# A change to a kernel

A Trainium2 kernel in raw Bass. Each change is traced through the code before it is run; then its result is given, and at the end why.

## The inputs

The reference program's inputs, by name, type and shape:

~~~text
x: float32 [1250, 768]
src: int32 [21250]
dst: int32 [21250]
edge_type_8: int32 [21250]
L0_gnn_W1: float32 [8, 768, 768]
L0_gnn_root1: float32 [768, 768]
L0_gnn_b1: float32 [768]
L0_gnn_W2: float32 [8, 768, 768]
L0_gnn_root2: float32 [768, 768]
L0_gnn_b2: float32 [768]
~~~

## The kernel

This version passes the check below. Parts that the changes do not touch are left out, as marked.

~~~python
import math
from contextlib import ExitStack
from itertools import islice
import concourse.bass as bass
from concourse import mybir
def rgcn_residual_layernorm(nc, x, src, dst, etype, w_all, b1, b2, out):
    f32, f32r, bf16, i32 = mybir.dt.float32, mybir.dt.float32r, mybir.dt.bfloat16, mybir.dt.int32
    f16 = mybir.dt.float16
    ALU, ACT, AX = mybir.AluOpType, mybir.ActivationFunctionType, mybir.AxisListType
    N, D = x.shape
    E = src.shape[0]
    Q = w_all.shape[0]
    R = Q // 2 - 1
    P = 128
    K = D // P
    HALF = D // 2
    T = -(-N // P)
    NT = -(-N // T)
    ROWS = [min(NT, N - t * NT) for t in range(T)]
    LOG_P = P.bit_length() - 1
    EP = max(p for p in range(1, P + 1) if E % p == 0)
    EJ = E // EP
    NB = R * T
    SEG = 2 * T
    MEAN_EDGES = NT * E / N / R
    FULL = int(MEAN_EDGES // P)
    OVER = 2
    BLOCKS = FULL + OVER
    assert FULL == 2 and R == 8
    DIV_SHIFT = 17
    DIV = -(-2 ** DIV_SHIFT // NT)
    assert all(d * DIV >> DIV_SHIFT == d // NT for d in range(N)) and N * DIV < 2 ** 24
# ... lines 33 to 37 left out
    TILES = [FULL] * (R - 1) + [FULL + OVER]
# ... lines 39 to 42 left out
    NSPLIT = 4
# ... lines 44 to 47 left out
    assert PLAIN % NSPLIT == 0 and all(n * T % NRAW == 0 for n in TILES)
    STEPS = 2 * T
    BANKS = 4
# ... lines 51 to 59 left out
    assert T % 2 == 0 and STEPS % BANKS == 0 and EJ % CJ == 0 and CHUNKS < STEPS and R == 8 and T == 10
    ctx = ExitStack()
    with ctx:
        def sb(name, shape, dt=f32):
            return ctx.enter_context(nc.sbuf_tensor(name, shape, dt))
        def sem(name):
            return ctx.enter_context(nc.semaphore(name))
        y = nc.dram_tensor("y", (R * N, D), f32).ap()
        inv_table = nc.dram_tensor("inv_table", (P * NB, 1), f32).ap()
        table = nc.dram_tensor("spill_table", (P * SPILL, 2), i32).ap()
        h_high = sb("h_high", [P, K, T * P], f32r)
        h_low = sb("h_low", [P, K, T * P], f32r)
        w_high = sb("w_high", [P, 2, K, HALF], f32r)
        w_low = sb("w_low", [P, 2, K, HALF], f32r)
        w_raw = sb("w_raw", [P, K, HALF])
        y_stage = sb("y_stage", [P, BANKS, HALF])
        bias = sb("bias", [P, D])
# ... lines 77 to 80 left out
        scale = sb("scale", [P, T * BLOCKS])
# ... lines 82 to 88 left out
        inv_count = sb("inv_count", [P, NB])
        identity = sb("identity", [P, P])
        column = sb("column", [P, P], bf16)
        column_i = sb("column_i", [P, P], i32)
        before = sb("before", [P, P], bf16)
        ones = sb("ones", [P, P], bf16)
        eps = sb("eps", [P, 1])
        stats = sb("stats", [P, 2, 2, 6])
        moments = sb("moments", [P, 2, 2])
        std = sb("std", [P, 2, 2])
        shift = sb("shift", [P, 2, 1])
# ... lines 100 to 109 left out
        top = nc.sbuf_base if isinstance(nc.sbuf_base, int) else nc.sbuf_base()
        region = sb("region", [P, (T + NRAW + 2 * NSPLIT + 2) * D + 2 * max(TILES) * P])
# ... lines 112 to 114 left out
        A0, G0, X0 = 0, T * D, (T + NRAW + 2 * NSPLIT) * D
        acc = at("acc", [P, T, D], f32, A0)
        raw = at("raw", [P, NRAW, D], f32, G0)
        g_high = at("g_high", [P, NSPLIT, D], f32r, G0 + NRAW * D)
        g_low = at("g_low", [P, NSPLIT, D], f32r, G0 + (NRAW + NSPLIT) * D)
        x_rows = at("x_rows", [P, 2, D], f32, X0)
        one_hot = at("one_hot", [P, 2, max(TILES), P], f32r, X0 + 2 * D)
        key_hot = at("key_hot", [EP, 2, CJ, NB], bf16, X0 + 2 * D)
        assert 2 * CJ * NB * 2 <= 2 * max(TILES) * P * 4
        is_key = at("is_key", [EP, NB, EJ], bf16, G0)
        assert NB * EJ * 2 <= (NRAW + 2 * NSPLIT) * D * 4
# ... lines 126 to 129 left out
        assert EF + 13 * EJ <= T * D
# ... lines 131 to 143 left out
        assert 2 * CJ * P * 2 <= 2 * D * 4
        prod = ctx.enter_context(nc.psum_tensor("prod", [P, BANKS, 512], f32))
        agg = ctx.enter_context(nc.psum_tensor("agg", [P, 2, 2, 512], f32))
        def block_sums(b):
            return (agg[:, 0, 1, 0:2 * NB], agg[:, 1, 0, 0:2 * NB], agg[:, 1, 1, 0:6 * T])[b]
        spread = agg[:, 1, 1, P:P + 3 * T]
        def turned(n, hh, t):
            return agg[:, t % 2 if n == 0 else 1, hh, 0:HALF]
# ... lines 152 to 154 left out
        relu_done = sem("relu_done")
# ... lines 156 to 188 left out
        y_stored = [sem(f"y_stored{s}") for s in range(BANKS)]
# ... lines 190 to 193 left out
        tile_used = sem("tile_used")
        bucket_added = sem("bucket_added")
        residual_loaded = [sem(f"residual_loaded{t}") for t in range(T)]
        x_biased = sem("x_biased")
        var_ready = sem("var_ready")
        std_ready = sem("std_ready")
        normed = sem("normed")
# ... lines 201 to 216 left out
        def behind(g):
            return LAYER * (g // R) + BEHIND[g % R] if isinstance(g, int) else PLAIN * (g - R) + LAYER
        def tiles(g):
            return TILES[g % R] if isinstance(g, int) else FULL
        def folded(g, b):
            return scaled(g) and b == tiles(g) - 1
        def scaled(g):
            return isinstance(g, int) and g % R == R - 1
        def first_of(g, t):
            return behind(g) + tiles(g) * t
        def tile_range(g, t):
            return range(tiles(g) * t, tiles(g) * (t + 1))
        PAIRED = LAYER
        def raw_slot(g, i):
            n = behind(g) + i if isinstance(g, int) else LAYER + i
# ... lines 232 to 235 left out
        def loads_before(g, i):
            if isinstance(g, int):
                return loads_of(raw_slot(g, i), behind(g) + i)
            return (g - R) * (PLAIN // NRAW) + loads_of(raw_slot(g, i), LAYER + i)
        def freed_by(g, i):
            if not isinstance(g, int):
                return behind(g) + i - NRAW + 1
            n = behind(g) + i
            return 1 + max([m for m in range(n) if (m % NWIDE if m < PAIRED else (m - PAIRED) % NRAW) == raw_slot(g, i)],
                           default=-1)
        def raw_rows(slot):
            return raw[:, slot, :] if slot < NRAW else x_rows[:, slot - NRAW, :]
# ... lines 248 to 251 left out
        def split_slot(g, i):
            return (i + (behind(g) if isinstance(g, int) else LAYER)) % NSPLIT
# ... lines 254 to 278 left out
        def last_pair(t):
            return (agg[:, 0, :, 0:HALF], prod[:, 0:2, 0:HALF], prod[:, 2:4, 0:HALF])[t % 3]
# ... lines 281 to 292 left out
        def bank_of(s):
            return s % BANKS
        block = ctx.enter_context(nc.Block())
        @block.sync
        def _(sp):
            def load_unit(q, h):
                u = unit(q, h)
                if not (isinstance(q, int) and u == 0):
# ... lines 301 to 304 left out
                m = of[q] if isinstance(q, int) else q
                w = w_all[bass.ds(m, 1), :, h * HALF:(h + 1) * HALF].rearrange("o (k p) n -> p (o k) n", p=P)
                sp.dma_start(w_raw[:], w).then_inc(w_loaded, 16)
            def store_y(yc, r, s):
                h, t = divmod(s, T)
                sp.wait_ge(y_staged, STEPS * yc + s + 1)
                for rows in parts_of(t):
                    sp.dma_start(y[bass.ds(r * N + t * NT + rows.start, rows.stop - rows.start),
                                   h * HALF:(h + 1) * HALF],
                                 y_stage[rows, s % BANKS, :]).then_inc(y_stored[s % BANKS], 16)
            def relation(q, yc, r):
                for s in range(STEPS):
                    store_y(yc, r, s)
                    if isinstance(q, int) and q == TABLE_END and s == 3:
                        sp.wait_ge(flags_counted, 1)
                        sp.dma_start(inv_table.rearrange("(p k) o -> p (k o)", p=P), inv_count[:])\
# ... lines 321 to 325 left out
            def load_x(t):
                if t >= 2:
                    sp.wait_ge(transposed, 2 * (t - 1))
                for rows in parts_of(t):
                    sp.dma_start(x_rows[rows, t % 2, :],
                                 x[t * NT + rows.start:t * NT + rows.stop, :]).then_inc(x_loaded[t % 2], 16)
            first = w_all[R:R + 1, :, 0:HALF].rearrange("o (k p) n -> p (o k) n", p=P)
# ... lines 333 to 343 left out
            for s in range(STEPS):
# ... lines 345 to 349 left out
                if s == 10:
                    sp.dma_start(bias[:], b1.rearrange("(o n) -> o n", o=1).to_broadcast([P, D]))\
# ... lines 352 to 358 left out
            for q in range(1, ROOT1):
                relation(q, q, q)
                if q == TABLE_END:
                    sp.wait_ge(bucket_added, 2 + T)
                    sp.dma_start(bias[:], b2.rearrange("(o n) -> o n", o=1).to_broadcast([P, D]))\
# ... lines 364 to 370 left out
            for t in range(T):
                sp.wait_ge(*((normed, t + 1) if t < T - 1 else (last_normed, 1)))
                for rows in parts_of(t):
                    sp.dma_start(out[t * NT + rows.start:t * NT + rows.stop, :], acc[rows, t, :])\
# ... lines 375 to 377 left out
        def _(pool):
            steps = [0]
            def link(ins):
                steps[0] += 1
                ins.then_inc(pool_step, 1)
                pool.wait_ge(pool_step, steps[0])
# ... lines 384 to 387 left out
            pool.memset(eps[:], EPS)
# ... lines 389 to 391 left out
            link(pool.memset(identity[:], 0.0))
            pool.affine_select(out=identity[:], in_=identity[:], compare_op=ALU.not_equal, fill=1.0, base=0,
# ... lines 394 to 400 left out
            def wait_y(layer, r):
                for s in range(BANKS):
                    pool.wait_ge(y_stored[s], 16 * PARTS * (STEPS // BANKS) * (stored_before(layer, r) + 1))
            def gather_tile(g, r, t, b, written):
# ... lines 405 to 408 left out
                pool.indirect_dma_start(raw_rows(slot), None, y[0:written * N, :],
                                        bass.IndirectOffsetOnAxis(
# ... lines 411 to 413 left out
            def load_scale(i):
                pool.indirect_dma_start(scale[:, i:i + 1], None, inv_table,
                                        bass.IndirectOffsetOnAxis(
                                            ap=scale_index[:].rearrange("p t b -> p (t b)")[:, i:i + 1], axis=0),
                                        bounds_check=inv_limit, oob_is_err=False).then_inc(scale_loaded, 16)
            def gather_relation(g, r, written=R, lookups=None):
                for t in range(T):
                    for b in range(tiles(g)):
# ... lines 422 to 424 left out
            def list_spilled():
                pool.wait_ge(table_cleared, 16)
                for j in range(EJ):
                    pool.indirect_dma_start(table, bass.IndirectOffsetOnAxis(ap=position[:, j:j + 1], axis=0),
# ... lines 429 to 434 left out
            def gather_spilled(layer, g):
                pool.wait_ge(positions_ready, 1)
                n = pool.value_load(spill_n[0:1, 0:1], min_val=0, max_val=SPILL)
                with pool.If(n > 0):
                    if layer == 0:
                        list_spilled()
                    pool.wait_ge(low_ready, NRAW + first_of(g, 0))
                    wait_y(layer, R - 1)
                    with pool.Fori(0, n) as i:
                        pool.wait_ge(spill_added[layer], NB * i + 1)
                        pool.tensor_copy(spill_index[:], spilled_edges[:, bass.ds(i, 1), 0])\
# ... lines 446 to 449 left out
                        pool.indirect_dma_start(raw[:, 0, :], None, y,
                                                bass.IndirectOffsetOnAxis(ap=spill_index[:], axis=0),
# ... lines 452 to 457 left out
            link(pool.memset(x_rows[:], 0.0))
# ... lines 459 to 465 left out
            gather_spilled(0, R - 1)
            wait_y(0, R - 1)
            gather_relation(R - 1, R - 1)
            def load_residual(t):
                pool.wait_ge(transposed, 2 * T + 2 * (t + 1))
                pool.dma_start(acc[0:ROWS[t], t, :], x[t * NT:t * NT + ROWS[t], :]).then_inc(residual_loaded[t], 16)
            pool.wait_ge(bias_loaded, 32)
            for t in range(T):
                load_residual(t)
            for t in range(T):
                pool.wait_ge(residual_loaded[t], 16)
                pool.wait_ge(h_low_ready, 4 * T)
                pool.tensor_tensor(acc[:, t, :], acc[:, t, :], bias[:], ALU.add).then_inc(x_biased, 1)
            for r in range(R - 1):
                wait_y(1, r)
                gather_relation(r + R, r)
            gather_spilled(1, 2 * R - 1)
            wait_y(1, R - 1)
            gather_relation(2 * R - 1, R - 1)
        @block.scalar
        def _(act):
            def high_of_unit(q, h, steps=None):
                u = unit(q, h)
                act.wait_ge(w_loaded, 16 * (u + 1))
                if not (isinstance(q, int) and q == 0):
                    act.wait_ge(prod_done, T * (u - 1) if steps is None else steps)
                act.activation(w_high[:, h], w_raw[:], ACT.Copy).then_inc(w_high_ready, 1)
            def high_of_tile(g, i, column):
                slot = raw_slot(g, i)
                act.wait_ge(raw_loaded[slot], 16 * (loads_before(g, i) + 1))
                act.wait_ge(tile_used, behind(g) + i + 1)
                if scaled(g):
                    act.wait_ge(scale_loaded, 16 * T * BLOCKS)
                    act.activation(g_high[:, split_slot(g, i), :], raw_rows(slot), ACT.Copy, scale=scale[:, column:column + 1])\
                        .then_inc(high_ready, 1)
                else:
                    act.activation(g_high[:, split_slot(g, i), :], raw_rows(slot), ACT.Copy).then_inc(high_ready, 1)
            def bucket(g, t):
                for b, i in enumerate(tile_range(g, t)):
                    high_of_tile(g, i, tiles(g) * t + b)
            def high_of_turn(n, t):
                for hh in range(2):
                    u = 2 * T * n + 2 * t + hh
                    act.wait_ge(transposed, u + 1)
                    act.activation(h_high[:, 3 * hh:3 * hh + 3, t * P:(t + 1) * P],
                                   turned(n, hh, t).rearrange("p (k n) -> p k n", n=P), ACT.Copy)\
                        .then_inc(h_high_ready, 1)
            def relu(t):
                act.wait_ge(bucket_added, 2 + order_of(R - 1, t) + 1)
                act.activation(acc[:, t, :], acc[:, t, :], ACT.Relu).then_inc(relu_done, 1)
            def stage_y(yc, k, s, bank):
# ... lines 517 to 523 stand in the diff
                    for what, g, _, t in actions(s):
                        if what == "sum":
                            bucket(g, t)
                    stage_y(yc, STEPS * q + s, s, bank_of(s))
                    for what, turn, _, t in actions(s):
                        if what == "turn":
                            high_of_turn(turn, t)
                    if s == 1:
                        high_of_unit(q, 1)
# ... lines 533 to 536 left out
            def high_spilled(layer, g):
                act.wait_ge(positions_ready, 1)
                n = act.value_load(spill_n[0:1, 0:1], min_val=0, max_val=SPILL)
                with act.If(n > 0):
                    act.wait_ge(tile_used, NSPLIT + first_of(g, 0))
                    with act.Fori(0, n) as i:
                        act.wait_ge(spill_loaded[layer], i * 16 + 16)
                        act.activation(g_high[:, 0, :], raw[:, 0, :], ACT.Copy).then_inc(spill_high[layer], 1)
                act.end_ifs()
            act.wait_ge(first_loaded, 16)
            act.activation(w_high[:, 0, 0:K // 2], w_raw[:, 0:K // 2], ACT.Copy).then_inc(first_high, 1)
            high_of_turn(0, 0)
            act.wait_ge(w_loaded, 16)
            act.activation(w_high[:, 0, K // 2:K], w_raw[:, K // 2:K], ACT.Copy).then_inc(w_high_ready, 1)
# ... lines 551 to 553 left out
            def copy_keys(c):
# ... lines 555 to 557 left out
                act.activation(key_hot[:, c % 2], is_key[:, :, c * CJ:(c + 1) * CJ].rearrange("p k j -> p j k"), ACT.Copy)\
# ... lines 559 to 569 left out
            def finish(layer):
# ... lines 571 to 574 left out
                for t in range(T):
                    if layer == 0 and t == T - 2:
                        high_of_unit(q + 1, 0, STEPS * q + FIRST_HALF)
                    if t + 1 < T:
                        bucket(g, t + 1)
                    if layer == 0:
                        relu(t)
                        if t:
                            high_of_turn(1, t - 1)
                    else:
                        deviation(t)
                        if t + 1 < T:
                            norm(t)
            def deviation(t):
                act.wait_ge(var_ready, t + 1)
                act.activation(std[:, t % 2, 0:1], moments[:, t % 2, 1:2], ACT.Sqrt, bias=eps[:]).then_inc(std_ready, 1)
            def norm(t):
                act.wait_ge(norm_ready, t + 1)
                act.activation(acc[:, t, :], acc[:, t, :], ACT.Identity, bias=shift[:, t % 2, :],
                               scale=std[:, t % 2, 1:2]).then_inc(normed, 1)
            matrix(2, 2, after=copied_ahead(2))
            matrix(3, 3, after=copied_ahead(3))
            for q in range(TABLE_END, ROOT1 - 1):
                matrix(q, q, pair_of(q))
            matrix(ROOT1 - 1, ROOT1 - 1, one_relation(R - 2, None))
            finish(0)
            matrix(ROOT1 + 1, stored_before(1, 0), last_turns)
            with act.Fori(1, R) as r:
                matrix(r + ROOT1 + 1, stored_before(1, r), one_relation(r + R - 1, None))
            finish(1)
        @block.tensor
        def _(pe):
            def transpose_half(rows, hh, bank):
                for k in range(3):
                    c = 3 * hh + k
                    mm = pe.transpose(bank[:, k * P:(k + 1) * P], rows[:, c * P:(c + 1) * P], identity[:])
                mm.then_inc(transposed, 1)
            def product(q, h, t, to, open_ended=False):
                n = K * 3
# ... lines 614 to 620 stand in the diff
            def unit_ready(q, h):
                pe.wait_ge(w_high_ready, unit(q, h) + 1)
                pe.wait_ge(w_low_ready, unit(q, h) + 1)
            def last_step(layer, s):
                h, t = last_part(s)
                q, stored = (ROOT1, ROOT2)[layer], STEPS * R * (layer + 1)
                if t == 0:
                    unit_ready(q, h)
                    pe.wait_ge(bucket_added, 2 + order_of(layer * R + R - 2, T - 2) + 1)
                elif t < 3:
                    pe.wait_ge(y_staged, stored - BANKS + 2 * (t - 1) + h + 1)
                elif h == 0:
                    pe.wait_ge(bucket_added, 2 + order_of(layer * R + R - 1, t - 3) + 1)
                product(q, h, t, last_pair(t)[:, h, :], open_ended=True).then_inc(prod_done, 1)
            def step(q, s, free):
# ... lines 636 to 640 left out
                product(q, h, t, prod[:, bank_of(s), 0:HALF]).then_inc(prod_done, 1)
            def bucket(g, t, onto=None):
                par = t % 2
                if onto is None:
                    pe.wait_ge(bucket_added, order_of(g, t) + 1)
                to = agg[:, par, :, 0:HALF] if onto is None else onto
                pe.wait_ge(one_hot_ready, order_of(g, t) + 1)
                for b, i in enumerate(tile_range(g, t)):
                    pe.wait_ge(low_ready, NRAW + behind(g) + i + 1)
# ... lines 650 to 656 stand in the diff
                    mm.then_inc(tile_used, 1)
            def last_bucket(g, t):
                pe.wait_ge(one_hot_ready, order_of(g, t) + 1)
                for c in range(2):
# ... lines 661 to 667 stand in the diff
                            mm.then_inc(tile_used, 1)
                    if not c:
                        mm.then_inc(half_summed, 1)
            def sum_rows():
                pe.wait_ge(rows_counted, 1)
                pe.matmul(agg[:, 1, 0, 0:NB], before[0:EP, :], small_bf[0:EP, 1, :], start=True, stop=True)\
                    .then_inc(rows_summed, 1)
            def sum_overs():
                pe.wait_ge(overs_counted, 1)
                pe.matmul(agg[:, 1, 0, 0:T], before[0:EP, :], small_bf[0:EP, 1, 0:T], start=True, stop=True)\
                    .then_inc(overs_summed, 1)
            def sum_flags():
                pe.wait_ge(flags_counted, 1)
                pe.matmul(agg[:, 1, 0, 0:1], before[0:EP, :], small_bf[0:EP, 2, 0:1], start=True, stop=True)
                pe.matmul(agg[:, 1, 1, 0:1], ones[0:EP, :], small_bf[0:EP, 2, 0:1], start=True, stop=True)\
                    .then_inc(flags_summed, 1)
            def sum_spilled(layer, g):
                pe.wait_ge(positions_ready, 1)
                n = pe.value_load(spill_n[0:1, 0:1], min_val=0, max_val=SPILL)
                with pe.If(n > 0):
                    pe.wait_ge(bucket_added, 2 + order_of(g, 0))
                    with pe.Fori(0, n) as i:
                        with pe.Fori(0, NB) as key:
                            pe.wait_ge(spill_low[layer], i + 1)
                            pe.wait_ge(spill_hot[layer], i * NB + key + 1)
                            for part in (g_high, g_low):
                                for c in range(2):
                                    mm = pe.matmul(agg[:, 1, c, 0:HALF], one_hot[:, 0, 0, :],
                                                   part[:, 0, c * HALF:(c + 1) * HALF],
                                                   start=part is g_high, stop=part is g_low, skip_group_check=True)
                            mm.then_inc(spill_summed[layer], 1)
                    pe.wait_ge(spill_added[layer], NB * n + 1)
                pe.end_ifs()
            def turn(n, t):
                if n == 0:
                    pe.wait_ge(x_loaded[t % 2], 16 * PARTS * (t // 2 + 1))
                else:
                    pe.wait_ge(relu_done, t + 1)
                rows = x_rows[:, t % 2, :] if n == 0 else acc[:, t, :]
                for hh in range(2):
                    u = 2 * T * n + 2 * t + hh
                    if t >= (1 if n else 2):
                        pe.wait_ge(h_low_ready, u - (1 if n else 3))
                    elif n:
                        pe.wait_ge(bucket_added, 2 + order_of(R - 1, 0))
                    transpose_half(rows, hh, turned(n, hh, t))
            def staged(yc):
                def free(s):
                    if isinstance(yc, int) and yc == 0 and s < BANKS:
                        return []
                    return [(y_staged, STEPS * yc + s + 1 - BANKS)]
                return free
            def first_of_second(s):
                wait = [(bucket_added, 2 + order_of(R - 1, T - 3 + s // 2) + 1)] if s < BANKS else \
                    staged(stored_before(1, 0))(s)
                return wait + ([(h_low_ready, 2 * T + 2 * s + 2)] if s < T else [])
            def table_chunk(c):
                pe.wait_ge(hot_ready, c + 1)
                pe.wait_ge(keys_copied, c + 1)
                for j in range(CJ):
# ... lines 728 to 732 left out
                    mm = pe.matmul(agg[:, 0, 0, 0:NB], dst_hot[:, c % 2, j, :], key_hot[:, c % 2, j, :],
                                   start=first, stop=last)
                mm.then_inc(chunk_counted, 1)
# ... lines 736 to 758 left out
            def finish(layer):
                for s in range(STEPS):
                    last_step(layer, s)
                    for what, a, _, t in finishing(layer)(s):
                        if what == "turn":
                            turn(a, t)
                        else:
                            if (layer, t) == (1, T - 1):
                                last_bucket(a, t)
                            else:
                                bucket(a, t, last_pair(t))
# ... lines 770 to 773 left out
            pe.nop().then_inc(tile_used, NSPLIT)
            def warm(n):
                for i in range(n):
                    pe.transpose(prod[:, BANKS - 1, 0:P], identity[:], identity[:])
# ... lines 778 to 796 left out
        def _(dve):
            steps = [0]
            def link(ins):
                steps[0] += 1
                ins.then_inc(dve_step, 1)
                dve.wait_ge(dve_step, steps[0])
            def low_of_unit(u, h=None, part=slice(0, K)):
                dve.wait_ge(w_high_ready, u + 1)
                h = h if h is not None else u % 2
                ins = dve.tensor_tensor(w_low[:, h, part], w_raw[:, part], w_high[:, h, part].bitcast(f32),
                                        ALU.subtract)
                if part.stop == K:
                    ins.then_inc(w_low_ready, 1)
            def low_of_half(u, t, psum):
                k = 3 * (u % 2)
                psum = psum.rearrange("p (k n) -> p k n", n=P)
                high = h_high[:, k:k + 3, t * P:(t + 1) * P].bitcast(f32)
                low = h_low[:, k:k + 3, t * P:(t + 1) * P]
                dve.wait_ge(h_high_ready, u + 1)
                dve.tensor_tensor(low, psum, high, ALU.subtract).then_inc(h_low_ready, 1)
            def mark(g, r, t):
                par = t % 2
                if not isinstance(g, int):
                    dve.wait_ge(tile_used, NSPLIT + behind(g) + FULL * (t - 1))
                elif (g, t) != (0, 0):
                    dve.wait_ge(tile_used, NSPLIT + first_of(*one_before(g, t)))
                for b in range(tiles(g)):
                    ins = dve.tensor_scalar(one_hot[:, par, b, :], column[:],
                                            dst_local[:, bass.ds(column_of(r, t, b), 1)], None, ALU.is_equal)
                ins.then_inc(one_hot_ready, 1)
            def cut_low(g, t, first=0, stop=FULL + OVER):
                for b, i in list(enumerate(tile_range(g, t)))[first:stop]:
                    dve.wait_ge(high_ready, behind(g) + i + 1)
                    p, low = (P // 2, g_high) if folded(g, b) else (0, g_low)
                    rows, high = raw_rows(raw_slot(g, i))[p:P], g_high[p:P, split_slot(g, i), :].bitcast(f32)
                    if scaled(g):
                        at_scale = tiles(g) * t + b
                        ins = dve.scalar_tensor_tensor(low[p:P, split_slot(g, i), :], rows,
                                                       scale[p:P, at_scale:at_scale + 1], high,
                                                       ALU.mult, ALU.subtract)
                    else:
                        ins = dve.tensor_tensor(low[p:P, split_slot(g, i), :], rows, high, ALU.subtract)
                    ins.then_inc(low_ready, 1)
            def prepare(g, r, t):
# ... lines 841 to 855 stand in the diff
            def low_of_turn(n, t):
                for hh in range(2):
                    u = 2 * T * n + 2 * t + hh
                    low_of_half(u, t, turned(n, hh, t))
            def matrix(q, actions, low_at=((2, 0, K), (12, 0, K))):
                order = [a[1:] for s in range(STEPS) for a in actions(s) if a[0] == "sum"]
                ready = n = 0
                for s in range(STEPS):
                    for what, *a in actions(s):
# ... lines 865 to 877 left out
            def add_spilled(layer, g):
                n = dve.value_load(spill_n[0:1, 0:1], min_val=0, max_val=SPILL)
                def shift_and_sum(i, key):
                    dve.wait_ge(spill_shifted[layer], i * (NB + 1) + key + 1)
                    dve.tensor_scalar(one_hot[:, 0, 0, :], column[:], spill_gid[:], None,
# ... lines 883 to 887 left out
                with dve.If(n > 0):
                    dve.wait_ge(spill_listed, 16)
                    dve.wait_ge(tile_used, NSPLIT + first_of(g, 0))
                    added(g - 1, T - 1)
                    dve.nop().then_inc(spill_added[layer], 1)
                    with dve.Fori(0, n) as i:
                        dve.tensor_copy(spill_gid[:], spilled_edges[:, bass.ds(i, 1), 1])\
                            .then_inc(spill_shifted[layer], 1)
                        dve.wait_ge(spill_high[layer], i + 1)
                        dve.tensor_tensor(g_low[:, 0, :], raw[:, 0, :], g_high[:, 0, :].bitcast(f32),
                                          ALU.subtract).then_inc(spill_low[layer], 1)
                        with dve.Fori(0, R) as r:
                            for t in range(T):
                                shift_and_sum(i, r * T + t)
                                a = acc[:, t, :].rearrange("p (c n) -> p c n", c=2)
                                dve.scalar_tensor_tensor(a, agg[:, 1, :, 0:HALF],
                                                         inv_count[:, bass.ds(r * T + t, 1)], a,
                                                         ALU.mult, ALU.add).then_inc(spill_added[layer], 1)
                                dve.wait_ge(spill_added[layer], i * NB + r * T + t + 2)
                dve.end_ifs()
            for slot_x in range(2):
                dve.memset(x_rows[NT // 32 * 32:P, slot_x], 0.0).then_inc(x_cleared, 1)
            dve.wait_ge(consts_set, 1)
            link(dve.tensor_copy(column[:], column_i[:]))
            dve.tensor_copy(row_base[:], row_base_i[:])
            dve.tensor_copy(twice[:, 0:P // 2], identity[0:P // 2, 0:P // 2])
            dve.tensor_copy(twice[:, P // 2:P], identity[0:P // 2, 0:P // 2])
            link(dve.tensor_copy(slot[:], slot_i[:]))
            dve.wait_ge(first_high, 1)
# ... lines 917 to 929 left out
            link(dve.tensor_scalar(tile, dl, float(DIV), None, ALU.mult))
# ... lines 931 to 933 left out
            link(dve.scalar_tensor_tensor(key, etype_f, float(T), tile, ALU.mult, ALU.add))
# ... lines 935 to 963 left out
            link(dve.scalar_tensor_tensor(dl, tile, float(-NT), dl, ALU.mult, ALU.add))
# ... lines 965 to 979 left out
            link(dve.tensor_scalar(small[0:EP, 1, :], agg[0:EP, 1, 0, 0:NB], -1.0, None, ALU.add))
            for b in range(0, NB, SEG):
                link(dve.tensor_tensor_scan(ranks[:].rearrange("p b j -> p (b j)"),
                                            go_on[:].rearrange("p b j -> p (b j)"),
                                            is_key[:, b:b + SEG, :].rearrange("p b j -> p (b j)"),
                                            0.0, ALU.mult, ALU.add))
# ... lines 986 to 989 left out
                for c in range(SEG):
                    ins = dve.scalar_tensor_tensor(ranks[:, c, :], ranks[:, c, :], small[0:EP, 1, b + c:b + c + 1],
                                                   is_key[:, b + c, :], ALU.add, ALU.mult)
                link(ins)
# ... lines 994 to 997 left out
            link(dve.scalar_tensor_tensor(over_bf[:], tile, 1.0, spos, ALU.add, ALU.mult))
# ... lines 999 to 1002 left out
            link(dve.tensor_tensor_scan(ranks[:, 0:T, :].rearrange("p b j -> p (b j)"),
                                        go_on[:, 0:T, :].rearrange("p b j -> p (b j)"),
                                        is_over[:].rearrange("p b j -> p (b j)"), 0.0, ALU.mult, ALU.add))
            dve.wait_ge(overs_summed, 1)
            link(dve.tensor_scalar(small[0:EP, 2, 0:T], agg[0:EP, 1, 0, 0:T], -1.0, None, ALU.add))
            for c in range(T):
                ins = dve.scalar_tensor_tensor(ranks[:, c, :], ranks[:, c, :], small[0:EP, 2, c:c + 1],
                                               is_over[:, c, :], ALU.add, ALU.mult)
            link(ins)
            sum_ranks(place, T)
            low_of_unit(5)
            dve.tensor_scalar(gid, spos, -1.0, 1.0, ALU.mult, ALU.add)
            link(dve.scalar_tensor_tensor(row, rank, float(FULL * P), spos, ALU.is_ge, ALU.add))
            link(dve.tensor_tensor(gid, gid, rank, ALU.mult))
            link(dve.scalar_tensor_tensor(gid, row, float(P), gid, ALU.mult, ALU.add))
# ... lines 1018 to 1021 left out
            dve.scalar_tensor_tensor(at_slot, in_folded, float(-P), place, ALU.mult, ALU.add)
            link(dve.tensor_copy(over_bf[:], in_folded))
            plain, in_fold = over_parts
            link(dve.tensor_tensor(in_fold[:], is_over[:], over_bf[:].unsqueeze(1).to_broadcast([EP, T, EJ]), ALU.mult))
            link(dve.tensor_tensor(plain[:], is_over[:], in_fold[:], ALU.subtract))
            dve.wait_ge(transposed, 2 * T)
            for c in range(CHUNKS):
# ... lines 1029 to 1037 left out
                for n, part in enumerate(over_parts):
                    dve.tensor_tensor(keyed[:, c % 2, :, 3 * T * n:3 * T * (n + 1)].rearrange("p j (t n) -> p j t n", n=3),
                                      part[:, :, cut].rearrange("p t j -> p j t").unsqueeze(3)
                                      .to_broadcast([EP, CJ, T, 3]), values.to_broadcast([EP, CJ, T, 3]), ALU.mult)
                dve.tensor_tensor(keyed[:, c % 2, :, 6 * T:KEYED].rearrange("p j (k n) -> p j k n", n=2),
                                  is_key[:, :, cut].rearrange("p k j -> p j k").unsqueeze(3)
                                  .to_broadcast([EP, CJ, NB, 2]),
                                  values[:, :, :, 0:2].to_broadcast([EP, CJ, NB, 2]), ALU.mult)\
# ... lines 1046 to 1051 left out
            dve.scalar_tensor_tensor(row, etype_f, float(N), src_f, ALU.mult, ALU.add)
            dve.scalar_tensor_tensor(gid, key, float(P), dl, ALU.mult, ALU.add)
# ... lines 1054 to 1067 left out
            for n, (to_dst, to_index, sums) in enumerate(parts):
                if n == FULL + 1:
                    dve.wait_ge(folded_spread, 1)
                dve.tensor_scalar(to_index, sums[:, :, 0], 0.5, float(NOWHERE), ALU.is_lt, ALU.mult)
                ins = dve.tensor_scalar(to_dst, sums[:, :, 1], -1.0, None, ALU.add)
            link(ins)
            for to_dst, to_index, sums in parts:
                ins = dve.scalar_tensor_tensor(to_index, sums[:, :, 0], -1.0, to_index, ALU.add, ALU.add)
            link(ins)
            for b in range(FULL):
                dve.tensor_tensor(main(bucket_index, b), main(index_f, b), row_base[:], ALU.add)
            for b in range(OVER):
                ins = dve.scalar_tensor_tensor(over(bucket_index, b), triples[b][:, :, 2], float(N), over(index_f, b),
                                               ALU.mult, ALU.add)
            link(ins)
            dve.nop().then_inc(indexed, 1)
            dve.nop().then_inc(low_ready, NRAW)
            link(dve.tensor_scalar(inv_count[:], agg[:, 0, 0, 0:NB], 1.0, None, ALU.max))
            link(dve.reciprocal(inv_count[:], inv_count[:]))
            at_scale = small[:, 0, 0:T * BLOCKS].rearrange("p (t b) -> p t b", b=BLOCKS)
            for b in range(FULL):
                ins = dve.scalar_tensor_tensor(at_scale[:, :, b], main(dst_local, b)[:, NB - T:NB], float(NB),
                                               column[:, NB - T:NB], ALU.mult, ALU.add)
            for b in range(OVER):
                ins = dve.scalar_tensor_tensor(at_scale[:, :, FULL + b], triples[b][:, :, 2], float(T),
                                               column[:, 0:T], ALU.mult, ALU.add)
            link(ins)
            for b in range(OVER):
                ins = dve.scalar_tensor_tensor(at_scale[:, :, FULL + b], over(dst_local, b), float(NB),
                                               at_scale[:, :, FULL + b], ALU.mult, ALU.add)
            link(ins)
# ... lines 1099 to 1101 left out
            dve.tensor_scalar(small[0:EP, 2, 0:1], agg[0:EP, 1, 0, 0:1], -1.0, None, ALU.add)
            link(dve.tensor_scalar(small[:, 3, 0:1], agg[:, 1, 1, 0:1], float(P - 1), None, ALU.add))
# ... lines 1104 to 1114 left out
            link(dve.scalar_tensor_tensor(spos, tile, float(SPILL), dl, ALU.mult, ALU.add))
            link(dve.scalar_tensor_tensor(spos, spos, float(-NOWHERE), flag, ALU.add, ALU.mult))
# ... lines 1117 to 1120 left out
            def finish(layer):
# ... lines 1122 to 1126 left out
                for t in range(T):
# ... lines 1128 to 1135 left out
                    if t + 1 < T:
                        cut_low(g, t + 1, 1)
                    if layer:
                        moments_of(t)
                    if t + 2 < T:
                        mark(g, R - 1, t + 2)
                    if layer and t + 1 < T:
                        scale_of(t)
                    elif layer == 0 and t:
                        low_of_turn(1, t - 1)
            def scale_of(t):
                dve.wait_ge(std_ready, t + 1)
                link(dve.reciprocal(std[:, t % 2, 1:2], std[:, t % 2, 0:1]))
                dve.tensor_scalar(shift[:, t % 2, :], moments[:, t % 2, 0:1], std[:, t % 2, 1:2], -1.0,
                                  ALU.mult, ALU.mult).then_inc(norm_ready, 1)
            def last_moments(g, t):
                dve.wait_ge(half_summed, 1)
                for c in range(2):
# ... lines 1154 to 1160 stand in the diff
            def moments_of(t):
                dve.wait_ge(bucket_added, 2 + T * (2 * R - 1) + t + 1)
                dve.bn_stats(stats[:, t % 2, 0, :], acc[:, t, 0:HALF])
                link(dve.bn_stats(stats[:, t % 2, 1, :], acc[:, t, HALF:D]))
                dve.bn_aggr(moments[:, t % 2, :], stats[:, t % 2].rearrange("p c s -> p (c s)")).then_inc(var_ready, 1)
            in_parts = ((4, 0, K // 2), (7, K // 2, K), (13, 0, K // 2), (16, K // 2, K))
            for q in range(TABLE_END, ROOT1 - 1):
                matrix(q, pair_of(q), low_at=in_parts)
            matrix(ROOT1 - 1, one_relation(R - 2, R - 2), low_at=((5, 0, K), (12, 0, K)))
            finish(0)
            matrix(ROOT1 + 1, last_turns)
            dve.wait_ge(x_biased, T)
            with dve.Fori(1, R) as r:
                matrix(r + ROOT1 + 1, one_relation(r + R - 1, r - 1), low_at=((5, 0, K), (12, 0, K)))
            finish(1)
            end = (T - 1) % 2
            dve.wait_ge(std_ready, T)
            link(dve.reciprocal(std[:, end, 1:2], std[:, end, 0:1]))
            dve.tensor_scalar(acc[:, T - 1, :], acc[:, T - 1, :], moments[:, end, 0:1], std[:, end, 1:2],
                              ALU.subtract, ALU.mult).then_inc(last_normed, 1)
def kernel(x, src, dst, edge_type_8, L0_gnn_W1, L0_gnn_root1, L0_gnn_b1, L0_gnn_W2, L0_gnn_root2, L0_gnn_b2):
    import numpy as np
    import concourse.bacc as bacc
    from concourse.bass_utils import run_bass_kernel_spmd
    W1, W2 = np.asarray(L0_gnn_W1), np.asarray(L0_gnn_W2)
    half = W1.shape[0] // 2
    w_all = np.concatenate([W1[1:half + 1], np.asarray(L0_gnn_root1)[None], W1[half + 1:], W1[:1],
                            np.asarray(L0_gnn_root2)[None], W2[1:], W2[:1]])
    arrays = {"x": x, "src": src, "dst": dst, "etype": edge_type_8, "w_all": w_all, "b1": L0_gnn_b1, "b2": L0_gnn_b2}
    arrays = {f"in_{k}": np.ascontiguousarray(v) for k, v in arrays.items()}
    nc = bacc.Bacc("TRN2", target_bir_lowering=False, num_devices=1)
# ... lines 1192 to 1197 left out
~~~

## The check

Each version is built for the chip and then run in the instruction-level simulator with its race detector on. The run must end, and the outputs must be finite and agree with the reference within bounds. A version can fail by a data race, a semaphore race, a deadlock, NaN or inf, wrong values, a read of memory that it has not written, or a refusal by the build. The simulator fills memory that was never written with NaN and refuses most reads of bytes that still belong to an earlier tile.

## Change 1, to the kernel above

~~~diff
--- before.py
+++ after.py
@@ -517,7 +517,7 @@
                 act.wait_ge(prod_done, k + 1)
                 if not (isinstance(yc, int) and yc == 0 and s < BANKS):
                     act.wait_ge(y_stored[s % BANKS], 16 * PARTS * ((STEPS // BANKS) * yc + s // BANKS))
-                act.activation(y_stage[:, s % BANKS, :], prod[:, bank, 0:HALF], ACT.Copy)\
+                act.activation(y_stage[0:NT, s % BANKS, :], prod[0:NT, bank, 0:HALF], ACT.Copy)\
                     .then_inc(y_staged, 1)
             def matrix(q, yc, actions=lambda s: [], after=None):
                 for s in range(STEPS):
@@ -614,7 +614,7 @@
                 for k in range(K):
                     for left, right in ((h_high, w_high), (h_high, w_low), (h_low, w_high)):
                         n -= 1
-                        mm = pe.matmul(to, left[:, k, t * P:(t + 1) * P], right[:, h, k, :],
+                        mm = pe.matmul(to[0:NT], left[:, k, t * P:t * P + NT], right[:, h, k, :],
                                        start=(k == 0 and left is h_high and right is w_high),
                                        stop=(n == 0 and not open_ended), skip_group_check=open_ended)
                 return mm
@@ -650,7 +650,7 @@
                     parts = (g_high,) if folded(g, b) else (g_high, g_low)
                     for part in parts:
                         for c in range(2):
-                            mm = pe.matmul(to[:, c, :], one_hot[:, par, b, :],
+                            mm = pe.matmul(to[0:NT, c, :], one_hot[:, par, b, 0:NT],
                                            part[:, split_slot(g, i), c * HALF:(c + 1) * HALF],
                                            start=(onto is None and b == 0 and part is g_high),
                                            stop=(b == tiles(g) - 1 and part is parts[-1]), skip_group_check=True)
@@ -661,7 +661,7 @@
                     for b, i in enumerate(tile_range(g, t)):
                         pe.wait_ge(low_ready, NRAW + behind(g) + i + 1)
                         for part in (g_high,) if folded(g, b) else (g_high, g_low):
-                            mm = pe.matmul(last_pair(t)[:, c, :], one_hot[:, t % 2, b, :],
+                            mm = pe.matmul(last_pair(t)[0:NT, c, :], one_hot[:, t % 2, b, 0:NT],
                                            part[:, split_slot(g, i), c * HALF:(c + 1) * HALF],
                                            start=False, stop=b == tiles(g) - 1, skip_group_check=True)
                         if c:
@@ -841,15 +841,14 @@
                 mark(g, r, t)
                 cut_low(g, t)
             def add(g, r, t):
-                used = first_of(g, t) if isinstance(g, int) else behind(g) + tiles(g) * t
-                dve.wait_ge(tile_used, NSPLIT + used + tiles(g))
-                a = acc[:, t, :].rearrange("p (c n) -> p c n", c=2)
+                dve.wait_ge(tile_used, NSPLIT + first_of(g, t) + tiles(g))
+                a = acc[0:NT, t, :].rearrange("p (c n) -> p c n", c=2)
                 if scaled(g):
-                    ins = dve.tensor_tensor(a, last_pair(t), a, ALU.add)
+                    ins = dve.tensor_tensor(a, last_pair(t)[0:NT], a, ALU.add)
                 else:
-                    onto = bias[:].rearrange("p (c n) -> p c n", c=2) if isinstance(g, int) and g == 0 else a
-                    ins = dve.scalar_tensor_tensor(a, agg[:, t % 2, :, 0:HALF], inv_count[:, bass.ds(r * T + t, 1)],
-                                                   onto, ALU.mult, ALU.add)
+                    onto = bias[0:NT].rearrange("p (c n) -> p c n", c=2) if isinstance(g, int) and g == 0 else a
+                    ins = dve.scalar_tensor_tensor(a, agg[0:NT, t % 2, :, 0:HALF],
+                                                   inv_count[0:NT, bass.ds(r * T + t, 1)], onto, ALU.mult, ALU.add)
                 ins.then_inc(bucket_added, 1)
             def added(g, t):
                 dve.wait_ge(bucket_added, 2 + order_of(g, t) + 1)
@@ -1154,7 +1153,7 @@
                     half = slice(c * HALF, (c + 1) * HALF)
                     if c:
                         dve.wait_ge(tile_used, NSPLIT + first_of(g, t) + tiles(g))
-                    link(dve.tensor_tensor(acc[:, t, half], last_pair(t)[:, c, :], acc[:, t, half], ALU.add))
+                    link(dve.tensor_tensor(acc[0:NT, t, half], last_pair(t)[0:NT, c, :], acc[0:NT, t, half], ALU.add))
                     ins = dve.bn_stats(stats[:, t % 2, c, :], acc[:, t, half])
                 link(ins)
                 dve.bn_aggr(moments[:, t % 2, :], stats[:, t % 2].rearrange("p c s -> p (c s)")).then_inc(var_ready, 1)
~~~

### Trace

1. The diff, hunk by hunk.
 - `stage_y`: the ACT copy from `prod` to `y_stage` covers partitions 0:NT instead of 0:128.
 - `product`: stationary `left[:, k, t*P:t*P+NT]`, output `to[0:NT]`, in `prod` banks or `last_pair(t)` banks.
 - PE `bucket`: output `to[0:NT, c, :]`, stationary `one_hot[:, par, b, 0:NT]`.
 - PE `last_bucket`: the same cut on `last_pair(t)`.
 - DVE `add`: the wait expression is rewritten, and `acc`, `last_pair`, `agg`, `bias` and `inv_count` are cut to 0:NT.
 - DVE `last_moments`: the add into `acc` is cut to 0:NT; the following `bn_stats` is unchanged.

2. Shapes. T = 10 = ceil(N/128), so N lies in 1153..1280 and NT = ceil(N/10) in 116..128. The slice `x_rows[NT // 32 * 32:P, slot_x]` in the memset would be empty at NT = 128, so NT is 116..127 and 1 to 12 partitions are dropped. `high_of_turn` fills three 128-column blocks per half through `3 * hh:3 * hh + 3`, so K = 6, D = 768, HALF = 384.

3. `stage_y`. Does a reader need `y_stage` rows NT..127? `store_y` reads `y_stage[rows, s % BANKS, :]` with `rows` from `parts_of(t)`, whose definition is left out. Its destination is `t * NT + rows.start`, which has to stay inside relation r's N rows and off the next tile's, so rows run below ROWS[t] <= NT. The semaphores keep their counts: one `y_staged` per step. Closed by the DMA's row slice.

4. `product` operands. `prod[:, bank_of(s), 0:HALF]` and `last_pair(t)[:, h, :]` are two-dimensional, so `to[0:NT]` cuts partitions from partition 0. A stationary of NT columns with NT output partitions agrees: for NT = 120, K = 128, M = 120, N = 384. Output is 384 fp32 = 1536 B, inside one 2 KiB bank. Legal.

5. PSUM bits. The Trainium skill's PSUM page says `first_mm` clears the bank over the quadrants written, ceil(M/32)*32 partitions. For M = 116..127 that is still all 128 partitions, and later matmuls set bits per quadrant. The `last_pair` chain opens with `product(..., open_ended=True)` and continues in `bucket(a, t, last_pair(t))`; both use 0:NT, so the accumulated partitions match. No partial sum is lost.

6. `bucket`. `to[0:NT, c, :]` is valid for `agg[:, par, :, 0:HALF]` and for all three forms of `last_pair`. The one-hot columns match destination rows with local index below NT, since `link(dve.scalar_tensor_tensor(dl, tile, float(-NT), dl, ...))` forms d mod NT. No edge is dropped. `tile_used` still rises by one per tile. Good.

7. The wait in `add`. Before: `first_of(g, t)` for an int, else `behind(g) + tiles(g) * t`. `first_of` returns `behind(g) + tiles(g) * t`, and `behind` and `tiles` both test `isinstance(g, int)` themselves. For g = 0, t = 0 both give NSPLIT + 0 + 2; for a loop-valued g the expressions are identical. Closed.

8. `add` operands. `last_pair(t)[0:NT]` keeps shape [NT, 2, 384]; `a` is [NT, 2, 384]; `inv_count[0:NT, ...]` is [NT, 1]. In the scaled case there is one PSUM input and one SBUF input; in the other, one PSUM tensor plus a pointer scalar. Legal.

9. Who now writes `acc[NT:128, t, :]`? Before, the first add (g == 0, `onto` = `bias`) wrote all 128 partitions of every `acc[:, t, :]`. It now writes 0:NT only, and so does every later `add`. The spill path writes whole partitions, but only under `If(n > 0)`, and it reads `acc` first. `load_residual` writes `acc[0:ROWS[t], t, :]`. So no printed line after setup initialises rows NT..127.

10. Who reads them? `relu(t)` runs `act.activation(acc[:, t, :], acc[:, t, :], ACT.Relu)` on all partitions. `turn(1, t)` takes `rows = acc[:, t, :]` and transposes 128 partitions against `identity`. Pool adds `bias` over `acc[:, t, :]`. `moments_of` and `last_moments` run `bn_stats` over `acc[:, t, ...]`, and `norm` reads the whole tile. None was cut.

11. Could those bytes already be finite? `acc` starts at A0 = 0 of `region`, shared with setup scratch bounded by `EF + 13 * EJ <= T * D` (7680 words). The printed views there, such as `small[0:EP, ...]` and is_key-like buffers, are on EP partitions, the largest divisor of E up to 128. If EP < 128, partitions EP..127 have no printed scratch writer at any column. If EP = 128 they hold leftovers in the columns used, and the words above the scratch end, towards tile 9 (columns 6912..7679), depend on EF. The view definitions are in left-out lines 126 to 143, so coverage cannot be settled exactly. A clear of `acc` could stand only in an unseen line; the old code needed none, because its first add covered all partitions. The visible memsets clear `x_rows`, `identity` and `eps`.

12. Does the dead data stay out of real outputs? A transposed bad row p lands in column p of `h_high` block t, and `product` now reads only columns up to NT, which keeps layer-2 products clean if the transpose merely moves data. If the transpose is evaluated as the product `in.T @ identity`, NaN times 0 spreads over every column and reaches the outputs. `bn_stats`, `std` and `norm` are per partition, and the store reads `acc[rows, t, :]`, so real rows are clean there. Even so, `relu`, `h_high`, `h_low` and the Pool add carry never-written NaN through computation.

13. Order on the leftover rows: `relu` waits on `bucket_added`, which DVE increments after its setup work, so stale scratch written by DVE is ordered before it. No race is apparent.

14. `last_moments`: the cut add is legal, and the following `bn_stats(acc[:, t, half])` is another full-partition read of rows NT..127, met much later than `relu(0)`.

15. Weighing. The matmul cuts, the bits, the waits and the stores all hold. The remaining fault is the lost initialisation of `acc` rows NT..127, first met in `relu` of layer 0 and the transposes behind it. NaN fill there is expected to show as a NaN on the way, and possibly in outputs. A pass would need scratch or an unseen clear to have left finite values in every such row and column. The forecast is a NaN failure.

Verdict before the run: it produces NaN or inf (chance of passing: 30 in 100).

### Result

The version read memory that it had not written, or went out of bounds.

~~~text
RuntimeError: Attempt to read data for sbuf tensor acc_49 (id: 47) accessed memory that's potentially conflicting with
  - slot_i_60 (line 114, 
~~~

## Trying a fix

Steps 9 to 11 found it: `acc_49` (id 47) is read where partitions NT..127 still belong to setup view `slot_i_60`, to which line 114 belongs; the message is cut there. A finite first write of those partitions is needed, and `add` at g == 0 is where the old kernel made it.

~~~diff
--- before.py
+++ after.py
@@ -843,4 +843,6 @@
             def add(g, r, t):
                 dve.wait_ge(tile_used, NSPLIT + first_of(g, t) + tiles(g))
+                if isinstance(g, int) and g == 0:
+                    link(dve.tensor_copy(acc[NT // 32 * 32:P, t, :], bias[NT // 32 * 32:P, :]))
                 a = acc[0:NT, t, :].rearrange("p (c n) -> p c n", c=2)
                 if scaled(g):
~~~

Copy and add together write all 128 partitions of each `acc[:, t, :]` before `bucket_added` rises, so `relu`, `turn`, Pool's add and `bn_stats` find finite bias values. The copy starts at partition 96 and overlaps the add below NT; `link` orders them. It adds T counts to `dve_step`, in straight code. The remaining risk is an unseen use of that count or a full-partition reader of cut PSUM rows, and both look unlikely. Chance of passing: 85 in 100.

The patched version passed the check.

The pass confirms that covering each `acc[:, t, :]` at first write removes the refusal; the patched version was not run on a chip. The message names no partitions: NT..127 is drawn from the code, and the pass bears it out, since the only rows that the copy covers and the add does not are those. It cures the fault and keeps every cut, giving up only a second DVE write and a wait per t at `g == 0`. The forecast's "find finite bias values" holds for `relu` alone: later readers find its result, in layer 1 plus `b2`. "in straight code" rests on left-out calls. Narrowing the readers is another place to mend.

## Why change 1 failed

The deciding rule is the check's: most reads of bytes that still belong to an earlier tile are refused, `relu`'s among them. Before the change, `add` at `g == 0` took `bias` as its addend instead of `acc`, so it covered all partitions of `acc[:, t, :]` without reading them. Each later full-row read relied on that write.

Harm on a chip is unclear. ACT and DVE rows stay apart, but the transpose mixes rows through `identity`, and whether a NaN pattern in the leftover rows would spread was not tested.

The trace in hindsight. The trace forecast named NaN, but the run was refused for a stale read; the cause was right, the way of failing was not. Steps 9 and 10 decided it: the lost full-row write and the uncut readers.

Step 11 is false in "The printed views there, such as `small[0:EP, ...]` and is_key-like buffers, are on EP partitions": `is_key` is placed at `G0`, outside `acc`, and `small` is also used on all partitions, as in `small[:, 3, 0:1]`. Its doubt over coverage rested on left-out lines, and the message answers only part of it: `slot_i` still owned some of the bytes.

Step 12's "carry never-written NaN through computation" and step 15's "NaN fill there is expected to show" did not come about: ownership was refused first. Step 15 is also false in that finite values left by scratch could give a pass: the check refuses a read such as `relu`'s of bytes that still belong to the scratch view, whatever they hold. Step 15's "first met in `relu`" remains a guess, since the message names no reader; the patched version passed without settling it.

To carry over. When a change narrows the first write of a buffer, check that each later read is narrowed to the same rows or that another write covers the rest before it. In this check, expect a stale-tile refusal where an earlier tile's bytes remain.
